# A change to a kernel

A Trainium2 kernel in raw Bass. Each change is traced through the code before it is run; then its result is given, and at the end why.

## The inputs

From the reference program:

~~~python
kernel_name = 'mk_prb_d1_jaxref_r8_32df17'
~~~

The reference program's inputs, by name, type and shape:

~~~text
L0_attn_x: float32 [8, 1024, 128]
L0_attn_W_off: float32 [128, 64]
L0_attn_b_off: float32 [64]
L0_attn_W_attn: float32 [128, 32]
L0_attn_b_attn: float32 [32]
L0_attn_W_out: float32 [128, 128]
L0_attn_b_out: float32 [128]
L0_ffn_router_w: float32 [8, 128]
L0_ffn_expert_bias: float32 [8]
L0_ffn_w1: float32 [8, 256, 128]
L0_ffn_w3: float32 [8, 256, 128]
L0_ffn_w2: float32 [8, 128, 256]
L0_ffn_sw1: float32 [2, 256, 128]
L0_ffn_sw3: float32 [2, 256, 128]
L0_ffn_sw2: float32 [2, 128, 256]
~~~

## The kernel

This version passes the check below. Parts that the changes do not touch are left out, as marked.

~~~python
from contextlib import ExitStack
import numpy as np
import concourse.bass as bass
from concourse import mybir
ALU = mybir.AluOpType
ACT = mybir.ActivationFunctionType
AX = mybir.AxisListType
F32 = mybir.dt.float32
F16 = mybir.dt.float16
I32 = mybir.dt.int32
I16 = mybir.dt.int16
U32 = mybir.dt.uint32
P = 128
BATCH, SEQ = 8, 1024
TOK = BATCH * SEQ
NT = TOK // P
BLK = 512
TPB = BLK // P
NB = TOK // BLK
TPS = SEQ // P
HEADS, POINTS = 8, 4
HP = HEADS * POINTS
E, NSH, HID = 8, 2, 256
NE = E + NSH
CHOICES = 2
PROJ = 2 * HP + E
NQ = 8
RING = 4
RUNS = [(0, 1, 8), (1, 7, 8), (1, 2, 7), (2, 6, 8), (2, 3, 6), (3, 5, 8), (3, 4, 5), (4, 5, 8), (5, 7, 8), (5, 6, 7), (6, 7, 8)]
PAIRS = [(u, v) for u, lo, hi in RUNS for v in range(lo, hi)]
NPAIR = len(PAIRS)
NEWS = [set(PAIRS[g]) - set(PAIRS[g - 1]) for g in range(1, NPAIR)]
assert len(set(PAIRS)) == NPAIR == E * (E - 1) // 2 and all(len(n) == 1 for n in NEWS)
COMER = [None] + [min(n) for n in NEWS]
EXTRAS = NPAIR - 1
TILES = NT
MAIN_STEPS = TILES // 2
XTILES = (EXTRAS + 1) // 2
STEPS = MAIN_STEPS + XTILES
SLOTS = TILES * P
ROWW = 137
CW, DEST = 128, 136
UNROLL = 8
FIELD = 3
PER_WORD = 5
HALF = 3
PER_LOAD = 5
WORDS = -(-TILES // PER_WORD)
XS = 4096.0
WS = 64.0
EPS = 1e-5
LO16, HI16 = 16, 8
GRP = 8
NG = HP // GRP
W1, W3, W2 = 0, HID, 2 * HID
WCOL = 3 * HID
UNITS = TOK // BLK * NSH * 2
ROUND = 8
PARTS = [(0, 2), (2, 5), (5, 10), (10, 16)]
PART_OF = [k for k, (lo, hi) in enumerate(PARTS) for _ in range(lo, hi)]
ROOT_AT = {1: 1, 2: 4, 3: 9}
COPY_FROM = 6
CSUM_BLOCK = 8
ATT = 4
APAIRS = NT // 2
TURNS = 4
ROWS_UNIT = 4
GAP_UNIT, SEG_UNIT, TAB_UNIT, TABLE_UNIT, LOGIT_UNIT, SIZE_UNIT = 3, 6, 10, 12, 12, 14
SPREAD_UNIT = UNITS - 4
REG_LOAD = 4
PACE_FROM, PACE = 9, 50
ADDS = 3
AHEAD, OUT_SEMS = 8, 8
EXTRA_FROM = 8
class Job:
    def __init__(self, t=None, i=None):
        self.t, self.i = t, i
        self.main = t is not None
        self.step = t // 2 if self.main else MAIN_STEPS + i
        self.turns = not self.main or t % 2 == 0
        self.experts = 2 if self.main else min(2, EXTRAS - 2 * i)
        self.cols = self.experts * HID
JOBS = ([Job(t=t) for t in range(EXTRA_FROM)] + [Job(i=i) for i in range(XTILES)]
        + [Job(t=t) for t in range(EXTRA_FROM, TILES)])
NJOB = len(JOBS)
TURN_ORDER = [job.step for job in JOBS if job.turns]
# ... lines 87 to 92 left out
FIRST_OF_TURN = [min(q for q in range(NJOB) if JOBS[q].turn == n) for n in range(STEPS)]
WRITE_AT = [min(n for n in range(AHEAD, STEPS) if FIRST_OF_TURN[n - AHEAD + 1] >= TPB * (i + 1) // ADDS + 3) for i in range(NB)]
LAST_EXTRA = max(job.place for job in JOBS if not job.main)
LAST_OF_TURN = [max(q for q in range(NJOB) if JOBS[q].turn == n) for n in range(STEPS)]
def comes_back(a):
    return max([g for g in range(a) if COMER[a] in PAIRS[g]], default=-1)
# ... lines 99 to 131 left out
def past(t, k):
    return not isinstance(t, int) or t >= k
def pipeline(eng, total, unroll, peel, parts, begin=lambda g: None):
    last = max(lag for lag, _ in parts)
    full = total // unroll
    for s in range(unroll * peel):
        if s % unroll == 0:
            begin(s // unroll)
        for lag, part in parts:
            if s >= lag:
                part((s - lag) // unroll, (s - lag) % unroll)
    if peel < full:
        with eng.Fori(peel, full) as g:
            begin(g)
            for r in range(unroll):
                for lag, part in parts:
                    part(g + (r - lag) // unroll, (r - lag) % unroll)
    for s in range(unroll * full, total + last):
        if s % unroll == 0:
            begin(s // unroll)
        for lag, part in parts:
            if s - lag < total:
                part((s - lag) // unroll, (s - lag) % unroll)
def straight(lo, hi, parts):
    for s in range(lo, hi):
        for lag, part, first, last in parts:
            if first <= s - lag < last:
                part((s - lag) // ROUND, (s - lag) % ROUND)
def rounds(eng, lo, hi, parts):
    with eng.Fori(lo, hi) as g:
        for u in range(ROUND):
            for lag, part, _, _ in parts:
                part(g + (u - lag) // ROUND, (u - lag) % ROUND)
def layer_kernel(nc, x, wall, wproj, bproj, w_out, b_out, const, out, sorted_rows, y_rows):
    with ExitStack() as ctx:
        def sb(name, shape, dt):
            return ctx.enter_context(nc.sbuf_tensor(name, shape, dt))
        def sem(name):
            return ctx.enter_context(nc.semaphore(name))
        pAB = ctx.enter_context(nc.psum_tensor("pAB", [P, 4, 512], F32))
        pA, pB = pAB[:, 0:2, :], pAB[:, 2:4, :]
        pY = ctx.enter_context(nc.psum_tensor("pY", [P, 2, 512], F32))
        pV = ctx.enter_context(nc.psum_tensor("pV", [P, 2, 512], F32))
        base = sb("base", [P, NT, P], F32)
        rows = sb("rows", [P, NT, ROWW], I32)
# ... lines 177 to 219 left out
        active = sb("active", [P, NPAIR], F32)
        slot = sb("slot", [P, NT], I32)
        first_x = sb("first_x", [P, 2 * BATCH], F32)
        tab16 = sb("tab16", [P, 2], F16)
        tab_f = sb("tab_f", [P, 2 + 2 * E], F32)
        words = sb("words", [1, 4, WORDS], I32)
        aw = sb("aw", [P, 2, TPB, NG, HI16, GRP], F32)
        aw_row = aw[:].rearrange("p s t g b h -> p (s t g b h)")
        tab_scr = aw_row[:, 2 * NT * HEADS:2 * NT * HEADS + (2 + 2 * E) * NPAIR].rearrange("p (m g) -> p m g", g=NPAIR)
        count = aw_row[:, 15 * P:16 * P]
        wmax = aw_row[:, 0:2 * NT * HEADS].rearrange("p (k t h) -> p k t h", k=2, h=HEADS)
        fl16 = [free_hi[:, NT * HP:].bitcast(F16), hot_row[:, 0:NT * HP]]
        idx = free_lo[:, NT * HP:].bitcast(I16)
        size = scratch_b.rearrange("p (t k) -> p t k", k=HP)
        whole = scratch_a.bitcast(I32).rearrange("p (t k) -> p t k", k=HP)
        signs = hot_row[:, 2 * NT * HP:3 * NT * HP].rearrange("p (t k) -> p t k", k=HP)
        offsets = proj[:, :, 0:HP]
        weight = proj[:, :, HP:2 * HP]
        proj_i16 = proj[:].bitcast(I16)
        ilo, ihi = proj_i16[:, :, 0:HP], proj_i16[:, :, HP:2 * HP]
        table = sb("table", [P, BATCH, 2, HI16 * GRP], F16)
        attn = sb("attn", [P, 2, 8], F32)
        attn_all = sb("attn_all", [P, NT], F32)
        xr = rows[:].rearrange("p (r k) w -> p r k w", k=2)
        xrT = units[:, 4:6, :].bitcast(F16).rearrange("p i c -> p (i c)").rearrange("p (r k s c) -> p r k s c", r=RING, k=2, s=2)
        xe = proj[:].bitcast(I32).rearrange("p t c -> p (t c)")[:, 0:EXTRAS * ROWW].rearrange("p (a w) -> p a w", w=ROWW)
        yt = xT[:].bitcast(F32).rearrange("p i s (t c) -> p (i s t) c", c=P)
        spread = hot_row[:, 0:TILES * 2 * E].rearrange("p (t m) -> p t m", m=2 * E)
        sides = early[:, 512:1536].rearrange("p (t k e) -> p t k e", k=2, e=E)
        share_w = early[:, 1536:1664].rearrange("p (t k) -> p t k", k=2)
        side_scr = early[:, 1664:1728].rearrange("p (r t k e) -> p r t k e", r=2, t=2, k=2)
        extra_w = early[:, 1728:1728 + NPAIR]
        small = sb("small", [P, RING, P], F32)
        vscr = small[:].rearrange("p (t r) c -> p t (r c)", t=2)
        tsel = small[:].rearrange("p r c -> p (r c)").bitcast(F16).rearrange("p (g c) -> p g c", g=BATCH * 2)
        rows16 = rows[:].bitcast(F16)
        rows32 = rows[:].bitcast(F32)
        xr16 = xr.bitcast(F16)
        xr32 = xr.bitcast(F32)
        xe16 = xe.bitcast(F16)
# ... lines 260 to 314 left out
        tsel_ready = sem("tsel_ready")
        first_done = sem("first_done")
        table_done = sem("table_done")
        table_ready = sem("table_ready")
        csum_done = sem("csum_done")
        sorted_in = sem("sorted_in")
        l1 = sem("l1")
        silu_done = sem("silu_done")
        hf_done = sem("hf_done")
        l2 = sem("l2")
        y_read = sem("y_read")
        hot_ready = sem("hot_ready")
        aw_ready = sem("aw_ready")
        hot_turned = [sem(f"hot_turned{r}") for r in range(TURNS)]
        v_done = sem("v_done")
        v_read = sem("v_read")
        attn_saved = sem("attn_saved")
# ... lines 332 to 351 left out
        def rows_landed(eng, step):
            n = TURN_ORDER.index(step)
            before = sum(1 if s < MAIN_STEPS else min(2, EXTRAS - 2 * (s - MAIN_STEPS)) for s in TURN_ORDER[n % AHEAD:n + 1:AHEAD])
            eng.wait_ge(d_in[n % AHEAD], 16 * before)
        def rows16_of(job, k):
            return xr16[:, job.step, k] if job.main else xe16[:, 2 * job.i + k]
        block = ctx.enter_context(nc.Block())
        @block.sync
        def _(sp):
            for q in range(NQ):
                sp.dma_start(base_blk[:, NB // NQ * q:NB // NQ * (q + 1), :],
                             x_blk[NB // NQ * q:NB // NQ * (q + 1)].rearrange("i p w -> p i w")).then_inc(x_in[q], 16)
                if q == NQ // 2 - 1:
                    for r in range(2):
                        sp.dma_start(wraw[:, r, 0:W2], wall[r, :, 0:W2]).then_inc(w_in[r], 16)
            for dst, src in [(wo[:], w_out), (bo_raw[:], b_out.broadcast_to([P, P]))] + [(c[k][:], const[k]) for k in const if k != "ident"]:
                sp.dma_start(dst, src).then_inc(const_in, 16)
            for r in range(2):
                sp.dma_start(second[:, :, r, :], wall[r, :, W2:WCOL].rearrange("p (h c) -> p h c", h=2)).then_inc(w2_ready, 16)
            sp.wait_ge(scratch_free, 1)
            for e in range(NSH, NE):
                sp.dma_start(second[:, :, e, :], wall[e, :, W2:WCOL].rearrange("p (h c) -> p h c", h=2)).then_inc(w2_ready, 16)
            def load_first(e):
                sp.dma_start(wraw[:, e % 2, 0:W2], wall[e, :, 0:W2]).then_inc(w_in[e % 2], 16)
            for e in range(NSH, 2 * NSH):
                sp.wait_ge(w_split, e - 1)
                load_first(e)
            for m in range(APAIRS):
                if m % 4 == 0:
                    sp.wait_ge(hot_ready, m // 4 + 1)
                if m >= TURNS:
                    sp.wait_ge(v_done, m + 1 - TURNS)
                sp.dma_start(hotT[:, m % TURNS].rearrange("p (k c) -> p k c", c=P),
                             hot[:, m // 4 % 2, 2 * (m % 4):2 * (m % 4) + 2].rearrange("p s g b h -> p (s g b h)"),
                             transpose=True).then_inc(hot_turned[m % TURNS], 16)
                if m % 4 == 3 and 2 * NSH + m // 4 < NE:
                    e = 2 * NSH + m // 4
                    sp.wait_ge(w_split, e - 1)
                    load_first(e)
            def write_block(i):
                sp.wait_ge(attn_added, i + 1)
                sp.dma_start(out_blk[i], base_blk[:, i, :]).then_inc(out_done, 16)
            def load_extra(a, landed):
                with sp.register(f"extra{a}") as tile:
                    sp.reg_load(tile, segi[0:1, 1, a:a + 1])
                    at = nc.s_assert_within(sp.snap(tile), 0, TILES - 1, skip_runtime_bounds_check_because="clamped")
                    sp.dma_start(xe[:, a - 1], sorted_tiles[bass.ds(at, 1)].rearrange("o p w -> p (o w)")).then_inc(landed, 16)
            sp.wait_ge(sorted_in, 16 * NT)
            for n, step in enumerate(TURN_ORDER):
                if n >= AHEAD:
                    sp.wait_ge(d_turn, n + 1 - AHEAD)
                if step < MAIN_STEPS:
                    sp.dma_start(xr[:, step], sorted_steps[step]).then_inc(d_in[n % AHEAD], 16)
                else:
                    if step == MAIN_STEPS:
                        sp.wait_ge(hot_ready, BATCH)
                        sp.wait_ge(aw_ready, 2 * BATCH)
                        sp.wait_ge(extras_ready, 1)
                    for a in range(2 * (step - MAIN_STEPS) + 1, min(2 * (step - MAIN_STEPS) + 2, EXTRAS) + 1):
                        load_extra(a, d_in[n % AHEAD])
                for i in range(NB):
                    if n == WRITE_AT[i]:
                        write_block(i)
            sp.wait_ge(out_done, 16 * NB)
        @block.tensor
        def _(pe):
# ... lines 418 to 472 left out
            def first_products(b, u):
                n, x, h = 8 * b + u, (u // 2) % 2, u % 2
                if past(n, 2):
                    pe.wait_ge(hf_done, n - 1)
                xi = lambda s: xT[:, bass.ds(2 * b + u // 4, 1), s, :].rearrange("p o c -> p (o c)")
                for bank, col in ((pA, W1), (pB, W3)):
                    w = slice(col + h * P, col + (h + 1) * P)
                    pe.matmul(bank[:, u % 2, :], whi[:, x, w], xi(0), start=True, stop=False)
                    pe.matmul(bank[:, u % 2, :], whi[:, x, w], xi(1), start=False, stop=False)
                    mm = pe.matmul(bank[:, u % 2, :], wlo[:, x, w], xi(0), start=False, stop=True)
                mm.then_inc(l1, 1)
# ... lines 484 to 496 left out
            def pick(g, u):
                m = ROUND * (g - ATT) + u
                pe.wait_ge(hot_turned[u % TURNS], 16 * (2 * (g - ATT) + u // TURNS + 1))
                if past(m, 2):
                    pe.wait_ge(v_read, m - 1)
                for k in range(2 * NG):
                    for s in range(2):
                        mm = pe.matmul(pV[:, u % 2, k * 64:(k + 1) * 64], hotT[:, u % TURNS, k * P:(k + 1) * P],
                                       table[:, bass.ds(2 * (g - ATT) + u // 4, 1), s, :].rearrange("p o c -> p (o c)"),
                                       start=(s == 0), stop=(s == 1))
                mm.then_inc(v_done, 1)
# ... lines 508 to 521 left out
            FIRST, SECOND = 2, 4
            FIRST_LEAD = SECOND - FIRST + 1
            loaded = []
            def load_experts(t):
                if t % (PER_WORD * PER_LOAD) == 0:
                    at = t // PER_WORD
                    _, now = nc.values_load_multi_w_load_instructions(
                        words[0:1, 0, at:min(at + PER_LOAD, WORDS)], engines=(mybir.EngineType.PE,), min_val=0,
                        max_val=2 ** (2 * FIELD * PER_WORD) - 1,
                        skip_runtime_bounds_check_because="every field is an expert")
                    loaded.extend(now)
            def expert(t, k):
                at = FIELD * (2 * (t % PER_WORD) + k)
                word = loaded[t // PER_WORD]
                return nc.s_assert_within((word >> at if at else word) % 2 ** FIELD, 0, E - 1,
                                          skip_runtime_bounds_check_because="every field is an expert")
            def first_weight(t, k, s, col):
                e = expert(t, k)
                return flat_w[:, (s * NE + NSH) * WCOL + col:][:, bass.ds(e * WCOL, P)]
            def second_weight(t, k, h):
                e = expert(t, k)
                return flat_w2[:, ((h * NE + NSH) * WCOL + W2) // 2:][:, bass.ds(e * (WCOL // 2), P)]
            def ready_expert(t, k):
                if t < TILES:
                    if k == 0:
                        load_experts(t)
                    pe.lower_val(expert(t, k) * WCOL)
            def ready_first(t, k, col):
                if t < TILES:
                    for s in range(2):
                        pe.lower_ap(first_weight(t, k, s, col), for_matmul_weights=True)
            def ready_second(t, k, h):
                if t < TILES:
                    pe.lower_ap(second_weight(t, k, h))
            def spread_sides():
                pe.wait_ge(spread_ready, 1)
                pe.wait_ge(y_read, NB)
                for b in range(2):
                    mm = pe.matmul(pY[:, b, :], c["ones"][:], spread.rearrange("p t m -> p (t m)")[:, b * BLK:(b + 1) * BLK],
                                   start=True, stop=True)
                mm.then_inc(sides_done, 1)
# ... lines 563 to 629 left out
        def _(act):
            for dst, src in [(wp_raw[:], wproj), (c["ident"][:], const["ident"]), (bp[:], bproj)]:
                act.dma_start(dst, src).then_inc(first_in, 16)
            def split_high(g, r):
                act.wait_ge(w_in[r], 16 * (g + 1))
                nc.scalar.activation(whi[:, bass.ds(2 * g + r, 1), 0:W2].rearrange("p o c -> p (o c)"),
                                     wraw[:, r, 0:W2], ACT.Copy, scale=WS).then_inc(w_split_hi, 1)
            def root(k):
                part = slice(TPB * PARTS[k][0], TPB * PARTS[k][1])
                act.wait_ge(var_ready, k + 1)
                nc.scalar.activation(st[:, 5, part], st[:, 4, part], ACT.Sqrt).then_inc(root_ready, 1)
# ... lines 641 to 643 left out
            def normalise(g, r):
                i = 4 * g + r
                act.wait_ge(scaled, PART_OF[i] + 1)
                if i >= 4:
                    act.wait_ge(rows_lo, i - 3)
                for j in range(TPB):
                    t = TPB * i + j
                    a = nc.scalar.activation(xs[:, r, j, :], base[:, t, :], ACT.Identity, bias=st[:, 1, t:t + 1],
                                             scale=st[:, 7, t:t + 1])
                a.then_inc(xs_ready, 1)
            def turned_copy(g, r):
                i = 4 * g + r
                act.wait_ge(turned, i + 1)
                for s, bank in enumerate((pA, pB) if i < COPY_FROM else (pA,)):
                    a = nc.scalar.copy(xT[:, bass.ds(i, 1), s, :].rearrange("p o c -> p (o c)"), bank[:, r % 2, :])
                a.then_inc(xt_ready, 1)
            def later_roots(g, r):
                for k, step in ROOT_AT.items():
                    if 4 * g + r == step:
                        root(k)
            def shared_high(g, r):
                i = 4 * g + r
                if i == CSUM_BLOCK:
                    act.wait_ge(const_in, 16 * n_const)
                    nc.scalar.copy(bo[:], bo_raw[:]).then_inc(wp_hi, 1)
                if i >= NB - NSH:
                    split_high(0, i - (NB - NSH))
            pipeline(act, NB, 4, 4, [(0, normalise), (1, shared_high), (2, turned_copy), (0, later_roots)])
            def exponentials(g, u):
                n = ROUND * g + u
                if n == SEG_UNIT + 1:
                    act.wait_ge(seg_done, 1)
                    nc.scalar.copy(count[0:NPAIR, :], pV[0:NPAIR, 1, P:2 * P]).then_inc(count_ready, 1)
                if n == TAB_UNIT + 1:
                    act.wait_ge(tab_done, 1)
                    nc.scalar.copy(seg_keep[:], pV[:, 1, 32:96].rearrange("p (k g) -> p k g", k=2)[:, :, 0:NPAIR]).then_inc(seg_kept, 1)
                if n == GAP_UNIT:
                    act.wait_ge(gap_ready, 1)
# ... lines 682 to 700 left out
            def silu_unit(b, u):
                n = 8 * b + u
                act.wait_ge(l1, n + 1)
                if past(n, 2):
                    act.wait_ge(hf_done, n - 1)
                nc.scalar.activation(silu[:, u % 2, :], pA[:, u % 2, :], ACT.Silu,
                                     scale=1 / (XS * WS)).then_inc(silu_done, 1)
            def routed_high(g, u):
                if u % 4 == 1:
                    split_high(g - (ATT - 1), u // 4)
            shared = [(0, silu_unit, 0, UNITS)]
            routing = shared[:1] + [(0, exponentials, 0, UNITS)] + shared[1:]
            both = shared + [(0, routed_high, ROUND * ATT, UNITS)]
            straight(0, 2 * ROUND, routing)
            rounds(act, 2, ATT, shared)
            act.wait_ge(scratch_free, 1)
            straight(ROUND * ATT, ROUND * (ATT + 1), both)
            rounds(act, ATT + 1, UNITS // ROUND, both)
            straight(UNITS, UNITS + 3, both)
            def r_xt(g, r):
# ... lines 721 to 724 left out
                if job.turn == 0:
                    act.wait_ge(v_done, APAIRS)
                if job.turn >= RING:
                    act.wait_ge(d_l1, LAST_OF_TURN[job.turn - RING] + 1)
                n = 2 if job.main else job.experts
                nc.scalar.copy(xrT[:, job.turn % RING, 0:n], pT16[:, job.turn % 2, 0:n]).then_inc(d_xt, 1)
                if job.turn == 0:
                    act.wait_ge(sides_done, 1)
                    nc.scalar.copy(sides.rearrange("p t k e -> p (t k e)"), pY[:].rearrange("p b c -> p (b c)")).then_inc(sides_ready, 1)
            def r_silu(g, r):
                q = UNROLL * g + r
                job = JOBS[q]
                act.wait_ge(d_a, q + 1)
                if q >= 2:
                    act.wait_ge(d_hf, q - 1)
                else:
                    act.wait_ge(hf_done, UNITS)
                    act.wait_ge(l2, UNITS)
                nc.scalar.activation(silu[:, q % 2, 0:job.cols], pAB[:, 2 * (q % 2), 0:job.cols], ACT.Silu,
                                     scale=1 / (XS * WS)).then_inc(d_silu, 1)
            pipeline(act, NJOB, UNROLL, NJOB // UNROLL, [(0, r_xt), (2, r_silu)])
        @block.gpsimd
        def _(pool):
            nc.gpsimd.memset(share[:], 2.0 / P).then_inc(share_set, 1)
            def rows_low(g, r):
                i = 4 * g + r
                pool.wait_ge(rows_hi, i + 1)
                pool.sem_inc(pool_go, 1)
                nc.gpsimd.tensor_tensor(rows16[:, bass.ds(TPB * i, TPB), P:2 * P], xs[:, r, :, :],
                                        rows16[:, bass.ds(TPB * i, TPB), 0:P], ALU.subtract).then_inc(rows_lo, 1)
            pipeline(pool, NB, 4, 1, [(0, rows_low)])
            pool.wait_ge(const_in, 16 * n_const)
            nc.gpsimd.tensor_copy(rows[:, :, DEST], c["dest"][:]).then_inc(meta_init, 1)
            pool.wait_ge(cw_pair, 1)
            for m, (choice, k) in enumerate(((5, 8), (4, 9))):
                nc.gpsimd.tensor_tensor(r8[:, choice], r8[:, choice], rt[:, k, :].unsqueeze(2).broadcast_to([P, NT, E]),
                                        ALU.mult).then_inc(cw_part, 1)
            pool.wait_ge(cw_part, 2)
            nc.gpsimd.tensor_tensor(rows32[:, :, CW:CW + E], r8[:, 5], r8[:, 4], ALU.add).then_inc(cw_ready, 1)
            pool.wait_ge(slot_ready, 1)
            pool.wait_ge(cw_ready, 1)
            pool.wait_ge(meta_init, 1)
            for t in range(NT):
                pool.wait_ge(hf_done, min(PACE_FROM + t * PACE // NT, UNITS))
                pool.indirect_dma_start(sorted_rows, bass.IndirectOffsetOnAxis(ap=slot[:, t:t + 1].bitcast(U32), axis=0),
                                        rows[:, t, :], None, bounds_check=SLOTS - 1).then_inc(sorted_in, 16)
            for i in range(NB):
                pool.wait_ge(l1, 4 * i + 4)
                nc.gpsimd.memset(yt[:, TPB * i:TPB * (i + 1)], 0.0).then_inc(y_cleared, 1)
            def r_send(job):
                t = job.t
                pool.wait_ge(d_y, max(job.place, LAST_EXTRA) + 1)
                if t >= OUT_SEMS:
                    pool.wait_ge(d_out[t % OUT_SEMS], 16 * (t // OUT_SEMS))
                pool.sem_inc(pool_go, 1)
                pool.indirect_dma_start(out_rows, bass.IndirectOffsetOnAxis(ap=xr[:, job.step, t % 2, DEST:DEST + 1].bitcast(U32), axis=0),
                                        yt[:, t], None, bounds_check=TOK - 1, oob_is_err=False,
                                        compute_op=ALU.add).then_inc(d_out[t % OUT_SEMS], 16)
            pool.wait_ge(out_done, 16 * NB)
            for job in JOBS:
                if job.main:
                    r_send(job)
            for t in range(TILES - OUT_SEMS, TILES):
                pool.wait_ge(d_out[t % OUT_SEMS], 16 * (t // OUT_SEMS + 1))
        @block.vector
        def _(dve):
            v = nc.vector
            steps = [0]
            def then(ins):
                steps[0] += 1
                ins.then_inc(dv, 1)
                dve.wait_ge(dv, steps[0])
            def split_low(g, r):
                row = lambda a: a[:, bass.ds(2 * g + r, 1), 0:W2].rearrange("p o c -> p (o c)")
                dve.wait_ge(w_split_hi, 2 * g + r + 1)
                v.scalar_tensor_tensor(row(wlo), wraw[:, r, 0:W2], WS, row(whi), ALU.mult, ALU.subtract).then_inc(w_split, 1)
            def block_statistics(i):
                if i % (NB // NQ) == 0:
                    dve.wait_ge(x_in[i // (NB // NQ)], 16)
                for t in range(TPB * i, TPB * (i + 1)):
                    ins = v.bn_stats(stats[:, t, :], base[:, t, :])
                ins.then_inc(stats_done, 1)
            def variances(k):
                part = slice(TPB * PARTS[k][0], TPB * PARTS[k][1])
                dve.wait_ge(stats_done, PARTS[k][1])
                of = lambda k: stats[:, part, k]
                v.tensor_tensor(st[:, 0, part], of(1), of(4), ALU.add)
                v.tensor_tensor(st[:, 2, part], of(2), of(5), ALU.add)
                then(v.tensor_tensor(st[:, 1, part], of(1), of(4), ALU.subtract))
                then(v.scalar_tensor_tensor(st[:, 3, part], st[:, 1, part], P / 4.0, st[:, 1, part], ALU.mult, ALU.mult))
                then(v.tensor_tensor(st[:, 2, part], st[:, 2, part], st[:, 3, part], ALU.add))
                v.tensor_scalar(st[:, 4, part], st[:, 2, part], 1.0 / P / (2 * XS) ** 2, EPS / (2 * XS) ** 2,
                                ALU.mult, ALU.add).then_inc(var_ready, 1)
            def scales(part):
                row = lambda k: st[:, k, TPB * PARTS[part][0]:TPB * PARTS[part][1]]
                dve.wait_ge(root_ready, part + 1)
                then(v.reciprocal(row(6), row(5)))
                then(v.tensor_tensor(row(6), row(6), row(4), ALU.mult))
                then(v.tensor_tensor(row(6), row(6), row(5), ALU.add))
                then(v.reciprocal(row(7), row(6)))
                v.scalar_tensor_tensor(row(1), row(0), -0.5, row(7), ALU.mult, ALU.mult).then_inc(scaled, 1)
# ... lines 826 to 854 left out
            def turned_low(g, r):
                i = 4 * g + r
                if i >= COPY_FROM:
                    dve.wait_ge(turned, i + 1)
                    v.tensor_copy(xT[:, i, 1, :], pB[:, r % 2, :]).then_inc(xt_low, 1)
            def rows_high(g, r):
                i = 4 * g + r
                dve.wait_ge(xs_ready, i + 1)
                v.tensor_copy(rows16[:, TPB * i:TPB * (i + 1), 0:P], xs[:, r, :, :]).then_inc(rows_hi, 1)
            def read_projections(g, r):
                i = 4 * g + r
                dve.wait_ge(proj_done, i + 1)
                v.scalar_tensor_tensor(proj[:, bass.ds(TPB * i, TPB), :],
                                       pV[:, r % 2, 0:TPB * PROJ].rearrange("p (j c) -> p j c", c=PROJ), 1 / (XS * WS),
                                       bp[:].unsqueeze(1).broadcast_to([P, TPB, PROJ]),
                                       ALU.mult, ALU.add).then_inc(proj_read, 1)
            def shared_low(g, r):
                i = 4 * g + r
                if i >= NB - NSH:
                    split_low(0, i - (NB - NSH))
            pipeline(dve, NB, 4, 4, [(0, later_parts), (0, rows_high), (2, turned_low), (4, read_projections), (2, shared_low)])
            def hf_unit(b, u):
                n = 8 * b + u
                dve.wait_ge(silu_done, n + 1)
                if past(n, 4):
                    dve.wait_ge(l2, n - 3)
                v.scalar_tensor_tensor(hbuf[:, u % 4, :], pB[:, u % 2, :], 1 / (XS * WS), silu[:, u % 2, :],
                                       ALU.mult, ALU.mult).then_inc(hf_done, 1)
            def add_shared(b, u):
                if u % 4 != 3:
                    return
                i = 2 * b + u // 4
                dve.wait_ge(l2, 4 * i + 4)
                row = base_blk[:, bass.ds(i, 1), :].rearrange("p o w -> p (o w)")
                v.scalar_tensor_tensor(row, pY[:, u // 4, :], 1.0, row, ALU.mult, ALU.add).then_inc(y_read, 1)
            shared_parts = [(0, hf_unit, 0, UNITS), (4, add_shared, 0, UNITS)]
            unit = [0]
            def shared_unit():
                straight(unit[0], unit[0] + 1, shared_parts)
                unit[0] += 1
# ... lines 895 to 898 left out
            def largest(values, eq, score, out_max, out_rank):
                then(v.tensor_reduce(out_max, values, AX.X, ALU.max))
                then(v.tensor_tensor(eq, values, wide8(out_max), ALU.is_equal))
                then(v.tensor_tensor(score, eq, from_last, ALU.mult))
                then(v.tensor_reduce(out_rank, score, AX.X, ALU.max))
# ... lines 904 to 966 left out
            idx3 = idx.rearrange("p (t k) -> p t k", k=HP)
            v.tensor_scalar(offsets, offsets, 127.5, -128.0, ALU.min, ALU.max).then_inc(clipped, 1)
            shared_unit()
            assert unit[0] >= TABLE_UNIT
            dve.wait_ge(table_done, 1)
            same = c["same_gather"][:].unsqueeze(1).broadcast_to([P, 8, HI16 * GRP])
            for k in range(2):
                ins = v.tensor_tensor(table[:, 4 * k:4 * k + 4].rearrange("p b s c -> p (b s) c"),
                                      pV[:, k, :].rearrange("p (g c) -> p g c", g=8), same, ALU.mult)
            ins.then_inc(table_ready, 1)
            shared_unit()
            assert unit[0] >= LOGIT_UNIT
# ... lines 979 to 999 left out
            def one_hot(g, u):
                batch = 2 * (g - ATT) + (u // 4 + 1)
                if u % 4 == 0 and past(batch, 2):
                    for r in range(TURNS):
                        dve.wait_ge(hot_turned[r], 16 * (batch - 1))
                src = proj_i16[:, bass.ds(TPS * batch, TPS), 0:HP].rearrange("p t (g h) -> p t g h", h=GRP)
                for k in range(LO16 // 4 * (u % 4), LO16 // 4 * (u % 4 + 1)):
                    ins = v.tensor_scalar(hot[:, (u // 4 + 1) % 2, :, :, k, :], src, float(k), None, ALU.is_equal)
                if u % 4 == 3:
                    ins.then_inc(hot_ready, 1)
            def weighted_high(g, u):
                half = (ROUND // 2) * (g - ATT) + (u // 2 + 1)
                if u % 2 == 0 and past(half, 2):
                    dve.wait_ge(v_read, 2 * half - 2)
                tiles = bass.ds(TPB * half, TPB)
                src = proj_i16[:, tiles, HP:2 * HP].rearrange("p t (g h) -> p t g h", h=GRP)
                w = proj[:, tiles, HP:2 * HP].rearrange("p t (g h) -> p t g h", h=GRP)
                for k in range(HI16 // 2 * (u % 2), HI16 // 2 * (u % 2 + 1)):
                    ins = v.scalar_tensor_tensor(aw[:, (u // 2 + 1) % 2, :, :, k, :], src, float(k), w,
                                                 ALU.is_equal, ALU.mult)
                if u % 2 == 1:
                    ins.then_inc(aw_ready, 1)
            def weigh(g, u):
                m = ROUND * (g - ATT) + u
                if u % 4 == 0 and past(m, 8):
                    dve.wait_ge(attn_saved, 2 * (g - ATT) + (u // 4 - 1))
                if u % 2 == 0:
                    dve.wait_ge(aw_ready, (ROUND // 2) * (g - ATT) + (u // 2 + 1))
                dve.wait_ge(v_done, m + 1)
                if past(m, 1):
                    dve.wait_ge(v_read, m)
                for t in range(2):
                    ins = v.tensor_tensor_reduce(vscr[:, t, :], pV[:, u % 2, t * 256:(t + 1) * 256],
                                                 aw[:, (u // 2) % 2, 2 * (u % 2) + t].rearrange("p g a h -> p (g a h)"),
                                                 1.0, 0.0, ALU.mult, ALU.add,
                                                 attn[:, u // 4, 2 * (u % 4) + t:2 * (u % 4) + t + 1])
                ins.then_inc(v_read, 1)
            def keep_sums(g, u):
                if u % 4 == 3:
                    m = ROUND * (g - ATT) + u
                    dve.wait_ge(v_read, m + 1)
                    v.tensor_copy(attn_all[:, bass.ds(ROUND * (2 * (g - ATT) + u // 4), 8)],
                                  attn[:, u // 4, :]).then_inc(attn_saved, 1)
            def routed_low(g, u):
                if u % 4 == 2:
                    split_low(g - (ATT - 1), u // 4)
            while unit[0] < ROUND * ATT - 8:
                shared_unit()
            assert unit[0] == ROUND * ATT - 8
            for n in range(8):
                shared_unit()
                one_hot(ATT - 1 + (n + 4) // ROUND, (n + 4) % ROUND)
                if n >= 4:
                    weighted_high(ATT - 1 + (n + 2) // ROUND, (n + 2) % ROUND)
            def extra_table():
                f = lambda k: seg[:, k, :]
                dve.wait_ge(seg_kept, 1)
                v.tensor_copy(segi[:, 0, :], seg_keep[:, 0, :])
                then(v.tensor_scalar(segi[:, 2, :], seg_keep[:, 0, :], TOK - 1.0, None, ALU.min))
                v.tensor_scalar(segi[:, 0, :], segi[:, 0, :], P - 1, None, ALU.bitwise_and)
                then(v.tensor_scalar(segi[:, 1, :], segi[:, 2, :], 7, None, ALU.logical_shift_right))
                then(v.tensor_copy(f(0), segi[:, 0, :]))
                then(v.tensor_tensor(f(1), f(0), seg_keep[:, 1, :], ALU.is_le))
                v.scalar_tensor_tensor(active[:], f(0), 0.0, f(1), ALU.is_gt, ALU.mult).then_inc(extras_ready, 1)
            def spread_out(g, u):
                if ROUND * g + u == SPREAD_UNIT:
                    for r in range(TURNS):
                        dve.wait_ge(hot_turned[r], 16 * (BATCH - 1))
                    v.tensor_tensor(spread, c["ident"][:, 0:TILES].unsqueeze(2).broadcast_to([P, TILES, 2 * E]),
                                    tab_f[:, 2:2 + 2 * E].unsqueeze(1).broadcast_to([P, TILES, 2 * E]),
                                    ALU.mult).then_inc(spread_ready, 1)
            def table_of_extras(g, u):
                if ROUND * g + u == UNITS - 1:
                    extra_table()
            start, end = ROUND * ATT, UNITS
            both = shared_parts[:1] + [(0, one_hot, start + 4, end - 4), (2, weigh, start, end),
                                       (1, weighted_high, start + 2, end - 2), (2, keep_sums, start, end),
                                       (0, routed_low, start, end)] + shared_parts[1:]
            straight(start, start + ROUND, both)
            rounds(dve, ATT + 1, UNITS // ROUND - 1, both)
            straight(UNITS - ROUND, UNITS + 4, both + [(0, spread_out, UNITS - ROUND, UNITS), (2, table_of_extras, UNITS - ROUND, UNITS)])
            extra_tile = {}
            def load_tiles(g, r):
                first = REG_LOAD * (UNROLL * g + r) + 1
                last = min(first + REG_LOAD, NPAIR)
                if first >= last:
                    return
                dve.wait_ge(extras_ready, 1)
                _, tiles = nc.values_load_multi_w_load_instructions(
                    segi[0:1, 1, first:last], engines=(mybir.EngineType.DVE,), min_val=0, max_val=TILES - 1,
                    skip_runtime_bounds_check_because="clamped")
                extra_tile.update(zip(range(first, last), tiles))
            def r_hf(g, r):
                q = UNROLL * g + r
                job = JOBS[q]
                dve.wait_ge(d_l1, q + 1)
                dve.wait_ge(d_silu, q + 1)
                if q >= 4:
                    dve.wait_ge(d_l2, q - 3)
                v.scalar_tensor_tensor(hbuf[:, q % 4, 0:job.cols], pAB[:, 2 * (q % 2) + 1, 0:job.cols], 1 / (XS * WS), silu[:, q % 2, 0:job.cols],
                                       ALU.mult, ALU.mult).then_inc(d_hf, 1)
            def side_products(g, r):
                job = JOBS[UNROLL * g + r]
                if job.main and job.turns:
                    rows_landed(dve, job.step)
                    if job.step == 0:
                        dve.wait_ge(sides_ready, 1)
                    if job.step >= 2:
                        dve.wait_ge(share_ready, job.step - 1)
                    v.tensor_tensor(side_scr[:, job.step % 2], xr32[:, job.step, :, CW:CW + E].unsqueeze(2).broadcast_to([P, 2, 2, E]),
                                    sides[:, 2 * job.step:2 * job.step + 2], ALU.mult).then_inc(side_parts, 1)
            def side_sums(g, r):
                job = JOBS[UNROLL * g + r]
                if job.main and job.turns:
                    dve.wait_ge(side_parts, job.step + 1)
                    v.tensor_reduce(share_w[:, 2 * job.step:2 * job.step + 2], side_scr[:, job.step % 2], AX.X, ALU.add).then_inc(share_ready, 1)
            def extra_shares(g, r):
                job = JOBS[UNROLL * g + r]
                if job.main:
                    return
                rows_landed(dve, job.step)
                for k in range(job.experts):
                    a = 2 * job.i + k + 1
                    v.tensor_tensor(extra_w[:, a:a + 1], xe32[:, a - 1, CW + COMER[a]:CW + COMER[a] + 1], active[:, a:a + 1],
                                    ALU.mult).then_inc(extra_parts, 1)
            def y_first(g, r):
# ... lines 1126 to 1130 left out
                if job.main:
# ... lines 1132 to 1134 left out
                    v.scalar_tensor_tensor(yt[:, job.t], pY[:, q % 2, 0:P], share_w[:, job.t, 0:1], yt[:, job.t],
                                           ALU.mult, ALU.add).then_inc(y_half, 1)
                else:
                    a = 2 * job.i + 1
                    dve.wait_ge(extra_parts, min(a + 1, EXTRAS))
                    dve.wait_ge(d_y, q)
                    row = yt[:, bass.ds(extra_tile[a], 1)].rearrange("p o c -> p (o c)")
                    v.scalar_tensor_tensor(row, pY[:, q % 2, 0:P], extra_w[:, a:a + 1], row, ALU.mult, ALU.add
                                           ).then_inc(y_half if job.experts == 2 else d_y, 1)
            def y_second(g, r):
                job = JOBS[UNROLL * g + r]
                q = job.place
                if job.experts < 2:
                    return
                dve.wait_ge(y_half, q + 1 if q <= LAST_EXTRA else q)
                if job.main:
                    v.scalar_tensor_tensor(yt[:, job.t], pY[:, q % 2, P:2 * P], share_w[:, job.t, 1:2], yt[:, job.t],
                                           ALU.mult, ALU.add).then_inc(d_y, 1)
                else:
                    a = 2 * job.i + 2
# ... lines 1155 to 1157 left out
            def add_attention(tile):
                row = base[:, bass.ds(tile, 1), :].rearrange("p o c -> p (o c)")
                return v.scalar_tensor_tensor(row, csum[:], attn_all[:, bass.ds(tile, 1)], row, ALU.mult, ALU.add)
            def r_attention(g, r):
                q = UNROLL * g + r
                for tile in range(ADDS * q, min(ADDS * (q + 1), NT)):
                    ins = add_attention(tile)
                    if tile % TPB == TPB - 1:
                        ins.then_inc(attn_added, 1)
            dve.wait_ge(y_read, NB)
            dve.wait_ge(attn_saved, BATCH)
            pipeline(dve, NJOB, UNROLL, NJOB // UNROLL, [(5, y_first), (0, r_attention), (0, load_tiles), (2, side_products), (5, y_second), (2, r_hf),
                                                         (3, side_sums), (2, extra_shares)])
def kernel(**inputs):
    import concourse.bacc as _bacc
    from concourse.bass_utils import run_bass_kernel_spmd as _run
    a = {k.replace("L0_attn_", "").replace("L0_ffn_", "f_"): np.asarray(v) for k, v in inputs.items()}
    wproj = np.concatenate([a["W_off"][:, 0::2], a["W_attn"], a["f_router_w"].T], axis=1)
    bproj = np.concatenate([a["b_off"][0::2], a["b_attn"], a["f_expert_bias"]])
    w1 = np.concatenate([a["f_sw1"], a["f_w1"]])
    w3 = np.concatenate([a["f_sw3"], a["f_w3"]])
    w2 = np.concatenate([a["f_sw2"], a["f_w2"]])
    by_half = w2.transpose(0, 2, 1).reshape(NE, HID // P, P, P).transpose(0, 2, 1, 3).reshape(NE, P, HID)
    wall = np.concatenate([w1.transpose(0, 2, 1), w3.transpose(0, 2, 1), by_half], axis=2)
    const = constants()
    arrays = {
        "x": a["x"], "wall": wall, "wproj": wproj, "bproj": np.broadcast_to(bproj[None, :], (P, PROJ)),
        "w_out": a["W_out"], "b_out": a["b_out"][None, :],
    }
    arrays = {k: np.ascontiguousarray(v) for k, v in arrays.items()}
    arrays |= {"c_" + k: np.ascontiguousarray(v) for k, v in const.items()}
    nc = _bacc.Bacc("TRN2", target_bir_lowering=False, num_devices=1)
    dram = {k: nc.dram_tensor("in_" + k, v.shape, mybir.dt.from_np(v.dtype), kind="ExternalInput").ap()
            for k, v in arrays.items()}
    out = nc.dram_tensor("out_dram", a["x"].shape, F32, kind="ExternalOutput").ap()
    sorted_rows = nc.dram_tensor("sorted_rows", [SLOTS, ROWW], I32, kind="Internal").ap()
    y_rows = nc.dram_tensor("y_rows", [CHOICES * TOK, P], F32, kind="Internal").ap()
    consts = {k: dram["c_" + k] for k in const}
    layer_kernel(nc, dram["x"], dram["wall"], dram["wproj"], dram["bproj"], dram["w_out"], dram["b_out"],
                 consts, out, sorted_rows, y_rows)
    got = _run(nc, [{"in_" + k: v for k, v in arrays.items()}], core_ids=[0])
    return got.results[0]["out_dram"]
~~~

## The check

Each version is built for the chip and then run in the instruction-level simulator with its race detector on. The run must end, and the outputs must be finite and agree with the reference within bounds. A version can fail by a data race, a semaphore race, a deadlock, NaN or inf, wrong values, a read of memory that it has not written, or a refusal by the build. The simulator fills memory that was never written with NaN and refuses most reads of bytes that still belong to an earlier tile. The race detector takes semaphore waits and drains, with what follows from them, as order. Queue order serves between TensorE's matmuls and transposes, except in the row-tile case below; on another engine it does not order a compute instruction's write after an earlier compute instruction's read, whatever the distance. It also counts as data races, when nothing orders them, two engines on one PSUM bank and 32-partition quadrant, reads included; two matmuls from different row tiles of one tiling mode into one bank and quadrant; and two Pool instructions in which different Q7 cores both read or both write the same 16 partitions, the cores being counted from each operand's start partition. A wait on an engine's compute instruction covers its earlier compute instructions. Most reads of SBUF or PSUM bytes last written under another tensor's name are refused, padding included.

## Change 1, to the kernel above

~~~diff
--- before.py
+++ after.py
@@ -69,6 +69,12 @@
 SPREAD_UNIT = UNITS - 4
 REG_LOAD = 4
 PACE_FROM, PACE = 9, 50
+AW_WORDS = 2 * TPS * HI16 * HP
+AW_AT = NT * P // 2
+AW_TILES = list(range(AW_AT // ROWW, -(-(AW_AT + AW_WORDS) // ROWW)))
+SORT_ORDER = AW_TILES + [t for t in range(NT) if t not in AW_TILES]
+AW_ROWS = len(AW_TILES)
+AW_UNIT = 27
 ADDS = 3
 AHEAD, OUT_SEMS = 8, 8
 EXTRA_FROM = 8
@@ -223,10 +229,15 @@
         tab16 = sb("tab16", [P, 2], F16)
         tab_f = sb("tab_f", [P, 2 + 2 * E], F32)
         words = sb("words", [1, 4, WORDS], I32)
-        aw = sb("aw", [P, 2, TPB, NG, HI16, GRP], F32)
-        aw_row = aw[:].rearrange("p s t g b h -> p (s t g b h)")
+        small = sb("small", [P, RING, P], F32)
+        work = sb("work", [P, 2048], F32)
+        aw_row = work[:]
         tab_scr = aw_row[:, 2 * NT * HEADS:2 * NT * HEADS + (2 + 2 * E) * NPAIR].rearrange("p (m g) -> p m g", g=NPAIR)
         count = aw_row[:, 15 * P:16 * P]
+        aw = rows[:].bitcast(F32).rearrange("p t w -> p (t w)")[:, AW_AT:AW_AT + AW_WORDS].rearrange(
+            "p (s t g b h) -> p s t g b h", s=2, t=TPS, g=NG, b=HI16)
+        parts = aw_row[:, 0:4 * BLK].rearrange("p (r t c) -> p r t c", r=4, t=2)
+        unread = small[:].rearrange("p r c -> p (r c)").bitcast(F16).rearrange("p (r c) -> p r c", r=4)
         wmax = aw_row[:, 0:2 * NT * HEADS].rearrange("p (k t h) -> p k t h", k=2, h=HEADS)
         fl16 = [free_hi[:, NT * HP:].bitcast(F16), hot_row[:, 0:NT * HP]]
         idx = free_lo[:, NT * HP:].bitcast(I16)
@@ -238,7 +249,6 @@
         proj_i16 = proj[:].bitcast(I16)
         ilo, ihi = proj_i16[:, :, 0:HP], proj_i16[:, :, HP:2 * HP]
         table = sb("table", [P, BATCH, 2, HI16 * GRP], F16)
-        attn = sb("attn", [P, 2, 8], F32)
         attn_all = sb("attn_all", [P, NT], F32)
         xr = rows[:].rearrange("p (r k) w -> p r k w", k=2)
         xrT = units[:, 4:6, :].bitcast(F16).rearrange("p i c -> p (i c)").rearrange("p (r k s c) -> p r k s c", r=RING, k=2, s=2)
@@ -249,8 +259,6 @@
         share_w = early[:, 1536:1664].rearrange("p (t k) -> p t k", k=2)
         side_scr = early[:, 1664:1728].rearrange("p (r t k e) -> p r t k e", r=2, t=2, k=2)
         extra_w = early[:, 1728:1728 + NPAIR]
-        small = sb("small", [P, RING, P], F32)
-        vscr = small[:].rearrange("p (t r) c -> p t (r c)", t=2)
         tsel = small[:].rearrange("p r c -> p (r c)").bitcast(F16).rearrange("p (g c) -> p g c", g=BATCH * 2)
         rows16 = rows[:].bitcast(F16)
         rows32 = rows[:].bitcast(F32)
@@ -318,6 +326,7 @@
         table_ready = sem("table_ready")
         csum_done = sem("csum_done")
         sorted_in = sem("sorted_in")
+        first_sorted = sem("first_sorted")
         l1 = sem("l1")
         silu_done = sem("silu_done")
         hf_done = sem("hf_done")
@@ -396,7 +405,8 @@
                     sp.reg_load(tile, segi[0:1, 1, a:a + 1])
                     at = nc.s_assert_within(sp.snap(tile), 0, TILES - 1, skip_runtime_bounds_check_because="clamped")
                     sp.dma_start(xe[:, a - 1], sorted_tiles[bass.ds(at, 1)].rearrange("o p w -> p (o w)")).then_inc(landed, 16)
-            sp.wait_ge(sorted_in, 16 * NT)
+            sp.wait_ge(first_sorted, 16 * AW_ROWS)
+            sp.wait_ge(sorted_in, 16 * (NT - AW_ROWS))
             for n, step in enumerate(TURN_ORDER):
                 if n >= AHEAD:
                     sp.wait_ge(d_turn, n + 1 - AHEAD)
@@ -405,7 +415,7 @@
                 else:
                     if step == MAIN_STEPS:
                         sp.wait_ge(hot_ready, BATCH)
-                        sp.wait_ge(aw_ready, 2 * BATCH)
+                        sp.wait_ge(aw_ready, BATCH)
                         sp.wait_ge(extras_ready, 1)
                     for a in range(2 * (step - MAIN_STEPS) + 1, min(2 * (step - MAIN_STEPS) + 2, EXTRAS) + 1):
                         load_extra(a, d_in[n % AHEAD])
@@ -705,12 +715,21 @@
                     act.wait_ge(hf_done, n - 1)
                 nc.scalar.activation(silu[:, u % 2, :], pA[:, u % 2, :], ACT.Silu,
                                      scale=1 / (XS * WS)).then_inc(silu_done, 1)
+            def sums(g, u):
+                m = ROUND * (g - ATT) + u
+                act.wait_ge(v_read, m + 1)
+                if past(m, 2):
+                    act.wait_ge(attn_saved, m - 1)
+                for t in range(2):
+                    a = nc.scalar.activation(unread[:, 2 * (u % 2) + t, :], parts[:, u % 2, t, :], ACT.Copy,
+                                             accum_out=attn_all[:, bass.ds(2 * m + t, 1)])
+                a.then_inc(attn_saved, 1)
             def routed_high(g, u):
                 if u % 4 == 1:
                     split_high(g - (ATT - 1), u // 4)
             shared = [(0, silu_unit, 0, UNITS)]
             routing = shared[:1] + [(0, exponentials, 0, UNITS)] + shared[1:]
-            both = shared + [(0, routed_high, ROUND * ATT, UNITS)]
+            both = shared + [(3, sums, ROUND * ATT, UNITS), (0, routed_high, ROUND * ATT, UNITS)]
             straight(0, 2 * ROUND, routing)
             rounds(act, 2, ATT, shared)
             act.wait_ge(scratch_free, 1)
@@ -764,10 +783,13 @@
             pool.wait_ge(slot_ready, 1)
             pool.wait_ge(cw_ready, 1)
             pool.wait_ge(meta_init, 1)
-            for t in range(NT):
-                pool.wait_ge(hf_done, min(PACE_FROM + t * PACE // NT, UNITS))
+            for n, t in enumerate(SORT_ORDER):
+                if n < AW_ROWS:
+                    pool.wait_ge(hf_done, PACE_FROM + n * (AW_UNIT - PACE_FROM) // AW_ROWS)
+                else:
+                    pool.wait_ge(hf_done, AW_UNIT + (n - AW_ROWS) * (PACE_FROM + PACE - AW_UNIT) // (NT - AW_ROWS))
                 pool.indirect_dma_start(sorted_rows, bass.IndirectOffsetOnAxis(ap=slot[:, t:t + 1].bitcast(U32), axis=0),
-                                        rows[:, t, :], None, bounds_check=SLOTS - 1).then_inc(sorted_in, 16)
+                                        rows[:, t, :], None, bounds_check=SLOTS - 1).then_inc(first_sorted if n < AW_ROWS else sorted_in, 16)
             for i in range(NB):
                 pool.wait_ge(l1, 4 * i + 4)
                 nc.gpsimd.memset(yt[:, TPB * i:TPB * (i + 1)], 0.0).then_inc(y_cleared, 1)
@@ -1008,38 +1030,29 @@
                 if u % 4 == 3:
                     ins.then_inc(hot_ready, 1)
             def weighted_high(g, u):
-                half = (ROUND // 2) * (g - ATT) + (u // 2 + 1)
-                if u % 2 == 0 and past(half, 2):
-                    dve.wait_ge(v_read, 2 * half - 2)
-                tiles = bass.ds(TPB * half, TPB)
+                batch, quarter = 2 * (g - ATT) + (u + 2) // 4, (u + 2) % 4
+                if quarter == 0:
+                    if past(batch, 2):
+                        dve.wait_ge(v_read, 4 * (batch - 1))
+                    else:
+                        dve.wait_ge(first_sorted, 16 * AW_ROWS)
+                tiles = bass.ds(TPS * batch, TPS)
                 src = proj_i16[:, tiles, HP:2 * HP].rearrange("p t (g h) -> p t g h", h=GRP)
                 w = proj[:, tiles, HP:2 * HP].rearrange("p t (g h) -> p t g h", h=GRP)
-                for k in range(HI16 // 2 * (u % 2), HI16 // 2 * (u % 2 + 1)):
-                    ins = v.scalar_tensor_tensor(aw[:, (u // 2 + 1) % 2, :, :, k, :], src, float(k), w,
-                                                 ALU.is_equal, ALU.mult)
-                if u % 2 == 1:
+                for k in range(HI16 // 4 * quarter, HI16 // 4 * (quarter + 1)):
+                    ins = v.scalar_tensor_tensor(aw[:, (u + 2) // 4 % 2, :, :, k, :], src, float(k), w, ALU.is_equal, ALU.mult)
+                if quarter == 3:
                     ins.then_inc(aw_ready, 1)
             def weigh(g, u):
                 m = ROUND * (g - ATT) + u
-                if u % 4 == 0 and past(m, 8):
-                    dve.wait_ge(attn_saved, 2 * (g - ATT) + (u // 4 - 1))
-                if u % 2 == 0:
-                    dve.wait_ge(aw_ready, (ROUND // 2) * (g - ATT) + (u // 2 + 1))
+                if past(m, 2):
+                    dve.wait_ge(attn_saved, m - 1)
+                if u % 4 == 0:
+                    dve.wait_ge(aw_ready, 2 * (g - ATT) + (u // 4 + 1))
                 dve.wait_ge(v_done, m + 1)
-                if past(m, 1):
-                    dve.wait_ge(v_read, m)
-                for t in range(2):
-                    ins = v.tensor_tensor_reduce(vscr[:, t, :], pV[:, u % 2, t * 256:(t + 1) * 256],
-                                                 aw[:, (u // 2) % 2, 2 * (u % 2) + t].rearrange("p g a h -> p (g a h)"),
-                                                 1.0, 0.0, ALU.mult, ALU.add,
-                                                 attn[:, u // 4, 2 * (u % 4) + t:2 * (u % 4) + t + 1])
-                ins.then_inc(v_read, 1)
-            def keep_sums(g, u):
-                if u % 4 == 3:
-                    m = ROUND * (g - ATT) + u
-                    dve.wait_ge(v_read, m + 1)
-                    v.tensor_copy(attn_all[:, bass.ds(ROUND * (2 * (g - ATT) + u // 4), 8)],
-                                  attn[:, u // 4, :]).then_inc(attn_saved, 1)
+                v.tensor_tensor(parts[:, u % 2].rearrange("p t c -> p (t c)"), pV[:, u % 2, :],
+                                aw[:, u // 4, 2 * (u % 4):2 * (u % 4) + 2].rearrange("p t g a h -> p (t g a h)"),
+                                ALU.mult).then_inc(v_read, 1)
             def routed_low(g, u):
                 if u % 4 == 2:
                     split_low(g - (ATT - 1), u // 4)
@@ -1049,8 +1062,8 @@
             for n in range(8):
                 shared_unit()
                 one_hot(ATT - 1 + (n + 4) // ROUND, (n + 4) % ROUND)
-                if n >= 4:
-                    weighted_high(ATT - 1 + (n + 2) // ROUND, (n + 2) % ROUND)
+                if n >= 6:
+                    weighted_high(ATT - 1, n)
             def extra_table():
                 f = lambda k: seg[:, k, :]
                 dve.wait_ge(seg_kept, 1)
@@ -1073,7 +1086,7 @@
                     extra_table()
             start, end = ROUND * ATT, UNITS
             both = shared_parts[:1] + [(0, one_hot, start + 4, end - 4), (2, weigh, start, end),
-                                       (1, weighted_high, start + 2, end - 2), (2, keep_sums, start, end),
+                                       (0, weighted_high, start, end - 2),
                                        (0, routed_low, start, end)] + shared_parts[1:]
             straight(start, start + ROUND, both)
             rounds(dve, ATT + 1, UNITS // ROUND - 1, both)
@@ -1165,7 +1178,7 @@
                     if tile % TPB == TPB - 1:
                         ins.then_inc(attn_added, 1)
             dve.wait_ge(y_read, NB)
-            dve.wait_ge(attn_saved, BATCH)
+            dve.wait_ge(attn_saved, APAIRS)
             pipeline(dve, NJOB, UNROLL, NJOB // UNROLL, [(5, y_first), (0, r_attention), (0, load_tiles), (2, side_products), (5, y_second), (2, r_hf),
                                                          (3, side_sums), (2, extra_shares)])
 def kernel(**inputs):
~~~

### Trace

1. Hunks in order.
   - Constants: AW_WORDS, AW_AT, AW_TILES, SORT_ORDER, AW_ROWS, AW_UNIT.
   - Buffers: `small` is declared earlier. New `work` [P,2048] holds tab_scr, count, wmax and `parts`. `aw` becomes a view of `rows`. `unread` is an f16 view of `small`. `attn` and `vscr` go.
   - Semaphore `first_sorted` is added.
   - SP: two sort waits, and aw_ready BATCH instead of 2*BATCH.
   - ACT: new `sums` at lag 3 writes `unread` and `attn_all`.
   - Pool: new sort order, pacing and semaphores.
   - DVE: `weighted_high` works per batch, `weigh` is one tensor_tensor into `parts`, `keep_sums` goes, the lags change, and the last wait is attn_saved APAIRS.

2. Geometry. AW_WORDS = 2*8*8*32 = 4096 and AW_AT = 64*128/2 = 4096, so aw is words 4096..8191 of the 64*137 = 8768 in `rows`. Tile 29 spans 3973..4109 and tile 59 spans 8083..8219. AW_TILES = range(4096//137 = 29, ceil(8192/137) = 60), 31 tiles, so every tile touching aw is listed. The split s=2, t=8, g=4, b=8, h=8 gives 4096. `work` is 8 KiB as the old aw was, and `attn` is gone, so space does not grow.

3. Are row bytes overwritten before the sort DMAs read them? Pool sends the 31 AW tiles first with `.then_inc(first_sorted ...)`. `weighted_high` for batches 0 and 1 takes `dve.wait_ge(first_sorted, 16 * AW_ROWS)` = 496, the full total, so shared counting among the DMAs in flight cannot pass it early. The other 33 DMAs read tiles 0..28 and 60..63, disjoint from aw. SP waits for both totals, 496 and 528, before it reads the sorted rows.

4. Can that wait deadlock? The 31st DMA needs hf_done 9 + 30*18//31 = 26. DVE meets the wait at n=6, after shared_unit for unit 30, so it has issued hf_done 31. slot_ready and cw_ready come from routing work placed before unit 24. No later DVE result is needed. The last of the other DMAs waits for 27 + 32*32//33 = 58, below UNITS = 64.

5. weighted_high by hand.
   - Prologue n=6,7 with g=3: batch -2+2 = 0, quarters 0 and 1, slot 0.
   - g=4, u=0,1: batch 0, quarters 2 and 3, aw_ready 1.
   - u=2..5: batch 1, slot 1, aw_ready 2. u=6: batch 2, slot 0, waits v_read 4*(2-1) = 4.
   - Pairs m=0..3 read batch 0, so 4 is exactly enough. At step 38 weigh(4) is issued before it, and v_read 4 came from weigh(3) at step 37.
   - Middle g=6, u=2: batch 5 waits v_read 16, which covers batch 3 in slot 1.
   - Last s=61: g=7, u=5, batch 7, quarter 3, aw_ready 8 = BATCH, matching SP's wait.
   Each quarter writes two of the eight k values, so all of a slot is written.

6. weigh by hand. Pair m=0 runs at step 34 and waits aw_ready 1, given at step 33. m=4 at step 38 waits aw_ready 2, given at 37. Slot u//4 equals batch parity, and tiles 2*(u%4) and the next are the pair's. Operands: PSUM 512 fp32, SBUF 512 fp32, output 512. There is one PSUM input, which is legal on VectorE. PE reuses a pV bank only after `pe.wait_ge(v_read, m - 1)`, and v_read is now attached to the single reader. `sums` does not touch PSUM.

7. Does removing `dve.wait_ge(v_read, m)` expose the scratch? `parts[:, u % 2]` alternates between words 0..511 and 512..1023 of `work`. Weigh(2) waits attn_saved 1, meaning sums(0) has read buffer 0; sums(0) itself waited for v_read 1. Weigh(31) waits attn_saved 30, that is sums(29). Reads and writes of `parts` are therefore ordered both ways. The first write lands on old wmax bytes; the earlier version overwrote those same bytes at an earlier unit of the same engine, and all these views carry the name `work`.

8. sums by hand. s=35 gives m=0: waits v_read 1 and writes unread slots 0,1 and attn_all 0,1. m=1 uses slots 2,3. m=2 waits attn_saved 1 before it reuses slots 0,1. In the dynamic loop g=5, u=0 gives sums(4,5), m=5. The tail straight(64,67) gives m=61-32 = 29, 30, 31. attn_saved ends at 32 = APAIRS, which DVE awaits before add_attention. Columns 2*m+t cover 0..63 once each.

9. Is the accumulator use sound? The Trainium skill's activation-table page says the accumulator output adds the fp32 results along the free dimension, so the f16 dump should not reduce precision. The skill does not say how the accumulator is cleared between instructions; ordinary accum_out use is one sum per instruction. Could the f16 dump overflow? pV selects one entry of an f16 high/low table through a one-hot, and aw holds one attention weight or zero, so finite values are expected. `unread` is 4*256 f16, exactly the 1024 halves in `small`.

10. tsel shares `small`. PE reads it for the table; DVE then waits table_done, later increments v_read, and ACT waits v_read before its first write to unread. Ordered.

11. A new cycle through ACT? sums(m) stands at ACT step m+35, after silu m+35. Weigh(m) at DVE step m+34 needs only silu up to m+34. Weigh(m) needs sums(m-2) at ACT step m+33, already passed if silu m+34 is done. PE pick(m) feeds a DVE that in the old code could also stand at step m+34 waiting for v_done, so PE gets no tighter bound. routed_high at ACT step 37 follows sums(2), needing DVE step 36; routed_low wants it at step 38. SP's load after m=7 waits w_split 4 from step 38, while pair 8 is weighed at 42. No cycle.

12. xr loads into aw bytes. TURN_ORDER starts with steps 0..3 (words below 1096), then 14 extra steps, then 4 onwards. Step 14 (tiles 28,29) is the first to reach word 4096; it is n=28, and waits d_turn 21. ACT makes its first d_xt only after every sums, hence after v_read 32, and routed PE work consumes d_xt. r_turn's own waits are left out, but reuse of two pT16 halves and four xrT slots needs that chain. xe lands in proj after aw_ready 8 and hot_ready 8, which cover the last proj readers.

13. Weighing. No fault follows from the printed lines. The riskiest access is aw overwriting row bytes that DMAs read; `dve.wait_ge(first_sorted, 16 * AW_ROWS)` closes it at the start, and the d_turn chain behind ACT's v_read waits at the end. Residual doubt rests on the left-out r_turn and accumulator semantics. The forecast is a pass.

Verdict before the run: it passes the check (chance of passing: 84 in 100).

### Result

The version passed the check. It also gave the right result on a Trainium2 chip.

## Why change 1 passed

A near version failed with a data race:

~~~text
RaceCondition: Single-core race (core 0)
WRITE(rows) without proper synchronization with prior op READ(rows) which is DVE instruction #514, but this WRITE is only synchronized with DVE instructions through #509. The current op is SDMA packets on HWDGE queue of SP (qSPDynamicHW) engines 0,1,2,3,4,5,6,7,8,9,10,11,12,13,14,15 (#77 on engine 0).
Prior Instruction I-16131 : DVE TensorTensor wait:S[v_done]>=27 out=[dt.float32@work_set:[[2048, 128], [1, 512]]] in=[dt.float32@pV_set:[[1024, 128], [1, 512]], dt.float32@rows_set+1024:[[8768, 128], [1, 512]]] op=AluOpType.mult  update:S[v_read]++1
[cut]
~~~

From that version to this one:

~~~diff
--- before.py
+++ after.py
@@ -70,5 +70,9 @@
 REG_LOAD = 4
 PACE_FROM, PACE = 9, 50
-AW_ROWS = -(-2 * TPS * HI16 * HP // ROWW)
+AW_WORDS = 2 * TPS * HI16 * HP
+AW_AT = NT * P // 2
+AW_TILES = list(range(AW_AT // ROWW, -(-(AW_AT + AW_WORDS) // ROWW)))
+SORT_ORDER = AW_TILES + [t for t in range(NT) if t not in AW_TILES]
+AW_ROWS = len(AW_TILES)
 AW_UNIT = 27
 ADDS = 3
@@ -231,5 +235,5 @@
         tab_scr = aw_row[:, 2 * NT * HEADS:2 * NT * HEADS + (2 + 2 * E) * NPAIR].rearrange("p (m g) -> p m g", g=NPAIR)
         count = aw_row[:, 15 * P:16 * P]
-        aw = rows[:].bitcast(F32).rearrange("p t w -> p (t w)")[:, 0:2 * TPS * HI16 * HP].rearrange(
+        aw = rows[:].bitcast(F32).rearrange("p t w -> p (t w)")[:, AW_AT:AW_AT + AW_WORDS].rearrange(
             "p (s t g b h) -> p s t g b h", s=2, t=TPS, g=NG, b=HI16)
         parts = aw_row[:, 0:4 * BLK].rearrange("p (r t c) -> p r t c", r=4, t=2)
@@ -780,11 +784,11 @@
             pool.wait_ge(cw_ready, 1)
             pool.wait_ge(meta_init, 1)
-            for t in range(NT):
-                if t < AW_ROWS:
-                    pool.wait_ge(hf_done, PACE_FROM + t * (AW_UNIT - PACE_FROM) // AW_ROWS)
+            for n, t in enumerate(SORT_ORDER):
+                if n < AW_ROWS:
+                    pool.wait_ge(hf_done, PACE_FROM + n * (AW_UNIT - PACE_FROM) // AW_ROWS)
                 else:
-                    pool.wait_ge(hf_done, AW_UNIT + (t - AW_ROWS) * (PACE_FROM + PACE - AW_UNIT) // (NT - AW_ROWS))
+                    pool.wait_ge(hf_done, AW_UNIT + (n - AW_ROWS) * (PACE_FROM + PACE - AW_UNIT) // (NT - AW_ROWS))
                 pool.indirect_dma_start(sorted_rows, bass.IndirectOffsetOnAxis(ap=slot[:, t:t + 1].bitcast(U32), axis=0),
-                                        rows[:, t, :], None, bounds_check=SLOTS - 1).then_inc(first_sorted if t < AW_ROWS else sorted_in, 16)
+                                        rows[:, t, :], None, bounds_check=SLOTS - 1).then_inc(first_sorted if n < AW_ROWS else sorted_in, 16)
             for i in range(NB):
                 pool.wait_ge(l1, 4 * i + 4)
~~~

The easiest thing to break was SP reloading `xr[:, step]` over `aw`, which now lies inside `rows`, while `weigh` still reads it. The near version put `aw` at words 0 to 4095. SP's loads of steps 0 to 3 fill words 0 to 1095 and add only the waits for the sort totals to SP's earlier ones. Of those earlier waits, the latest on the pairs is `v_done` 28, before the last transpose. It stands behind PE's wait for `v_read` 26, so it covers the reads of pairs 0 to 25 only. The message names a DVE read of 512 words at `rows_set+1024`, waiting `v_done` 27, so pair 26. Pair 26 reads words 1024 to 1535, and of the loads before `extras_ready` only step 3, words 822 to 1095, overlaps them. That write was ordered only after DVE #509, not #514.

Here `AW_AT = NT * P // 2` moves `aw` to words 4096 to 8191, clear of steps 0 to 3. The next turns are the extras, and at the first of them SP executes `sp.wait_ge(extras_ready, 1)`. DVE raises that in `extra_table`, which `(2, table_of_extras, UNITS - ROUND, UNITS)` runs at step 65, after `weigh` of pair 31 in the same step. By the check's stated rule, a wait on an engine's compute instruction covers its earlier compute instructions, so every read of `aw` is ordered before step 4 and later loads. Step 14, turn 28, is the first to touch `aw`.

The trace in hindsight. The forecast was right. Step 12 decided it: it looked at the right access, with right numbers (step 14, turn 28, `d_turn` 21), but closed it through `d_turn` and the left-out `r_turn`. The printed `sp.wait_ge(extras_ready, 1)` already closes it at turn 4, without that chain. Step 12 cites `aw_ready` and `hot_ready` from the same place and omits this one. Step 13 therefore carried a doubt that printed lines remove. Step 9 rested on accumulator behaviour; the correct values in the simulator and on the chip settle it for this kernel. The passing runs also bear out steps 4 and 11: no deadlock.

To carry over. When scratch is moved into a buffer that later DMAs refill, find which refills are issued before the first wait that covers the scratch's last read, and compare their word ranges with the scratch.
